# A change to a kernel

A Trainium2 kernel in raw Bass. Each change is traced through the code before it is run; then its result is given, and at the end why.

## The inputs

From the reference program:

~~~python
kernel_name = 'mk_adaln_ffn_d1_seqx_r4_8bed85'
~~~

The reference program's inputs, by name, type and shape:

~~~text
x: float32 [64, 64, 1024]
cond_128: float32 [64, 128]
fside_S_0: float32 [64]
L0_cond_weight: float32 [64, 16, 9]
L0_cond_c_weight: float32 [64, 128]
L0_ffn_gate: float32 [8, 16]
L0_ffn_kernel: float32 [1024, 1024]
L0_ffn_bias: float32 [1024]
L0_ffn_lora_A: float32 [16, 32, 1024]
L0_ffn_lora_B: float32 [16, 1024, 32]
L0_ffn_lora_A_shared: float32 [32, 1024]
L0_ffn_lora_B_shared: float32 [1024, 32]
~~~

## The kernel

This version passes the check below.

~~~python
import numpy as np
import concourse.bass as bass
from concourse import mybir
from contextlib import ExitStack
F32 = mybir.dt.float32
F32R = mybir.dt.float32r
ALU = mybir.AluOpType
ACT = mybir.ActivationFunctionType
AX = mybir.AxisListType
P = 128
NS, C, L = 64, 64, 1024
D = 1024
G, CG, TAPS = 4, 16, 9
CD = 128
NL, R = 16, 32
NB = 8
SB = NS // NB
J = 8
CL, CH = 4, 4
M = L // J
MB = M + 1
HALO = TAPS // 2
KC = 8
TT = SB * C // P
NG = SB * G
CHUNKS = 8
XSTART = [0, 16, 32, 48, 65, 81, 97, 113, MB]
XHALF = 528
XSTAGE = 17 * NG
CONVS = 2 * G
CBANKS = 3
R8 = 8
RQ = R // R8
STACK = 3 * R
POOL_X = (0, 2, 4, 6)
def adaln_ffn(nc, x, cond, cond_bias, conv_w, cond_w, gate, kern, bias,
              lora_a, lora_b, lora_as, lora_bs, out):
    b_scratch = nc.dram_tensor("b_scratch", [2, NB, R, D], F32, kind="Internal").ap()
    x_v = x.rearrange("n (g ch cl) l -> (n g) ch cl l", g=G, ch=CH)
    out_v = out.rearrange("n (g ch cl) l -> (n g) ch cl l", g=G, ch=CH)
    kern_v = kern.rearrange("(ma mm jh jl) d -> ma jh mm (jl d)", ma=4, mm=32, jh=4)
    la_v = lora_a.rearrange("n (r q) l -> (n r) q l", q=RQ)
    ctx = ExitStack()
    with ctx:
        def sb(name, shape, dt=F32):
            return ctx.enter_context(nc.sbuf_tensor(name, shape, dt))
        def ps(name, shape):
            return ctx.enter_context(nc.psum_tensor(name, shape, F32))
        def sem(name):
            return ctx.enter_context(nc.semaphore(name))
        def early(*specs):
            with ExitStack() as own:
                return [own.enter_context(nc.sbuf_tensor(*s)) for s in specs]
        la, lb = early(("la", [P, RQ, L], F32), ("lb", [P, NL, J, R], F32))
        lb_ord, be = early(("lb_ord", [P, J * RQ, NL, R8], F32), ("be", [P, RQ, D], F32R))
        w_hi = sb("w_hi", [P, KC, D], F32R)
        bs_rep, = early(("bs_rep", [P, J, 3, R], F32))
        w_raw, = early(("w_raw", [P, KC, D], F32))
        w_lo = sb("w_lo", [P, KC, D], F32R)
        la_lo, = early(("la_lo", [P, KC, RQ, P], F32R))
        y_hi = sb("y_hi", [P, KC * CL * CH, NG], F32R)
        y_lo = sb("y_lo", [P, KC * CL * CH, NG], F32R)
        x_hi = sb("x_hi", [P, G, MB, SB], F32R)
        x_lo = sb("x_lo", [P, G, MB, SB], F32R)
        x_in = sb("x_in", [P, CL, L + 2 * HALO])
        la_hi, = early(("la_hi", [P, KC, RQ, P], F32R))
        lbt, = early(("lbt", [P, RQ, D], F32))
        res = sb("res", [P, CL, D])
        t_hi = sb("t_hi", [P, 2, G, P], F32R)
        t_lo = sb("t_lo", [P, 2, G, P], F32R)
        x_stage = sb("x_stage", [P, 2, XSTAGE])
        cond_nat, cw_nat, cond_t, cw_rep, gmix_st = early(
            ("cond_nat", [NS, CD], F32), ("cw_nat", [C, CD], F32), ("cond_t", [CD, NS], F32),
            ("cw_rep", [P, G, P], F32), ("gmix_st", [P, 2, NB * R8], F32R))
        y_add = sb("y_add", [P, 2, 512])
        y_stage = sb("y_stage", [P, 2, 512])
        as_st, = early(("as_st", [P, L], F32R))
        bias_all = sb("bias_all", [P, D])
        a_eff = sb("a_eff", [P, NB, KC, R])
        taps, = early(("taps", [P, C, 2 * J], F32))
        b_cur = sb("b_cur", [P, D], F32R)
        as_rep, = early(("as_rep", [P, L], F32))
        ax_st = sb("ax_st", [P, 512], F32R)
        ax_sum = sb("ax_sum", [R, 512])
        bs_st, = early(("bs_st", [P, D], F32R))
        a_cur = sb("a_cur", [P, KC, 2, R], F32R)
        bs_nat = sb("bs_nat", [P, J, R])
        sb("bs_st_rest", [P, 256])
        ctx_all = sb("ctx_all", [P, G, NS])
        ident = sb("ident", [P, P])
        gate_nat = sb("gate_nat", [NB, NL])
        gate_rep = sb("gate_rep", [NB, NL, R8])
        diag = sb("diag", [P, R8])
        gmix = sb("gmix", [P, NB, R8])
        bias_nat = sb("bias_nat", [G, CG])
        bias_col = sb("bias_col", [P, G])
        bias_rep = sb("bias_rep", [G, P])
        main = [ps(f"main{i}", [P, D]) for i in range(2)]
        conv = [ps(f"conv{i}", [P, 512]) for i in range(CBANKS)]
        rank = ps("rank", [P, 512])
        taps_zero, halo_zero, ident_ready = sem("taps_zero"), sem("halo_zero"), sem("ident_ready")
        taps_in, ctx_in, bs_in, as_in = sem("taps_in"), sem("ctx_in"), sem("bs_in"), sem("as_in")
        gate_cp = sem("gate_cp")
        gate_in, la_in = sem("gate_in"), [sem(f"la_in{ma}") for ma in range(4)]
        lb_in = [sem(f"lb_in{h}") for h in range(2)]
        kern_in = [sem(f"kern_in{ma}") for ma in range(4)]
        gmix_hi, gmix_lo = sem("gmix_hi"), sem("gmix_lo")
        bias_in, cbias_in = sem("bias_in"), sem("cbias_in")
        thi_done, tlo_done = sem("thi_done"), sem("tlo_done")
        gate_tr, bias_rep_done, bcol_done = sem("gate_tr"), sem("bias_rep_done"), sem("bcol_done")
        ctx_tr, ctx_cp, ctx_mm, ctx_done = sem("ctx_tr"), sem("ctx_cp"), sem("ctx_mm"), sem("ctx_done")
        bs_cp, bs_tr, bs_hi, bs_lo = sem("bs_cp"), sem("bs_tr"), sem("bs_hi"), sem("bs_lo")
        as_hi, as_lo = sem("as_hi"), sem("as_lo")
        w_mm, w_sum, whi_done, wlo_done = sem("w_mm"), sem("w_sum"), sem("whi_done"), [sem(f"wlo_done{i}") for i in range(2)]
        diag_done, gmix_done = sem("diag_done"), sem("gmix_done")
        lahi_done, lalo_done, lb_ordered = sem("lahi_done"), sem("lalo_done"), sem("lb_ordered")
        a_mm, a_done = sem("a_mm"), sem("a_done")
        lb_tr, lbt_done, be_mm = sem("lb_tr"), sem("lbt_done"), sem("be_mm")
        be_hi, be_lo, be_out = sem("be_hi"), sem("be_lo"), sem("be_out")
        x_first = [sem(f"x_first{i}") for i in range(2)]
        x_loaded, xt_done, xhi_done, xlo_done = sem("x_loaded"), sem("xt_done"), sem("xhi_done"), sem("xlo_done")
        xlo_pool = sem("xlo_pool")
        conv_ready, conv_free, y_turned = sem("conv_ready"), sem("conv_free"), sem("y_turned")
        yhi_done, ylo_done = sem("yhi_done"), sem("ylo_done")
        ylo_own = sem("ylo_own")
        ahi_done, acur_done, b_loaded = sem("ahi_done"), sem("acur_done"), sem("b_loaded")
        ax_ready, ax_half, ax_summed = sem("ax_ready"), sem("ax_half"), sem("ax_summed")
        axhi_done, axlo_done = sem("axhi_done"), sem("axlo_done")
        tile_done, main_free = sem("tile_done"), sem("main_free")
        res_ready = sem("res_ready")
        stored = [sem(f"stored{c}") for c in range(TT)]
        block = ctx.enter_context(nc.Block())
        def y_part(y, mh, g):
            return y[:, mh * 64:(mh + 1) * 64, :].rearrange("p q (n g) -> p q n g", g=G)[:, :, :, g]
        def y_turn(i):
            return y_stage[:, i % 2, :].rearrange("p (q n) -> p q n", n=SB)
        def x_chunk(t, c):
            m0, m1 = XSTART[c], XSTART[c + 1]
            return t[:, :, m0:m1, :].rearrange("p g m n -> p m g n")
        def x_turn(c):
            m = XSTART[c + 1] - XSTART[c]
            return x_stage[:, c % 2, 0:m * NG].rearrange("p (m n g) -> p m g n", n=SB, g=G)
        def toeplitz(t, i):
            at = (J - 1 - i % J) * CG
            return t[:, i // J, :, at:at + CG].rearrange("p g (l h) -> p g l h", h=CH)
        def toeplitz_in(i):
            return taps[:, :, i].rearrange("p (g h l) -> p g l h", g=G, h=CH)
        def bs_cols(t, h):
            return t.rearrange("q (p j) -> q j p", j=J)[:, 4 * h:4 * h + 4, :]
        def bs_turned(t):
            return t.rearrange("q (j p) -> q j p", j=4)
        def a_out(k):
            return main[k // 4][:, (k % 4) * 256:(k % 4 + 1) * 256]
        def la_chunk(k):
            return (la[:, :, (k // 2) * 256:(k // 2 + 1) * 256]
                    .rearrange("p q (m h l) -> p q h m l", h=4, l=2)[:, :, :, :, k % 2])
        def la_turned(t, k):
            return t[:, k, :, :].rearrange("p q (h m) -> p q h m", h=4)
        def ordered(t, jl):
            return t.rearrange("p (q l h m) -> p q l h m", l=2, h=4, m=32)[:, :, jl]
        def natural(t, jl):
            return t.rearrange("p (q m h l) -> p q h m l", m=32, h=4, l=2)[:, :, :, :, jl]
        def lb_part(n4):
            ns = slice(4 * n4, 4 * n4 + 4)
            return (lb_ord[:, :, ns, :].rearrange("p (j q) n r -> p n j q r", q=RQ),
                    lb[:, ns, :, :].rearrange("p n j (r q) -> p n j q r", q=RQ))
        def w_bank(m):
            return rank if m < 8 else conv[(m - 8) % CBANKS]
        def y_split(b, i):
            if i % G == 3:
                return ylo_own, b * 2 + (i // G + 1)
            return ylo_done, b * (CONVS - 2) + (i + 1 - i // G)
        def x_split(b, c):
            if not isinstance(b, int):
                return xlo_done, (b - 1) * CHUNKS + (c + 1 + CHUNKS - len(POOL_X))
            if c in POOL_X:
                return xlo_pool, sum(1 for i in POOL_X if i <= c)
            return xlo_done, c + 1 - sum(1 for i in POOL_X if i <= c)
        def load_x(eng, b):
            for ch in range(CH):
                rows = x_v[bass.ds(b * NG, NG), ch, :, :]
                eng.dma_start(x_in[ch * NG:(ch + 1) * NG, :, HALO:HALO + L], rows).then_inc(x_loaded, 16)
        @block.sync
        def _(sp):
            sp.dma_start(gate_nat[:, :], gate).then_inc(gate_in, 16)
            for ma in range(4):
                cols = slice(ma * 256, (ma + 1) * 256)
                sp.dma_start(la[:, :, cols], la_v[:, :, cols]).then_inc(la_in[ma], 16)
                if ma == 1:
                    sp.dma_start(cond_nat[:, :], cond).then_inc(ctx_in, 16)
                    sp.dma_start(cw_nat[:, :], cond_w).then_inc(ctx_in, 16)
                    sp.dma_start(bs_nat[:, :, :], lora_bs.rearrange("(p j) r -> p j r", j=J)).then_inc(bs_in, 16)
                    sp.dma_start(bias_nat[:, :], cond_bias.rearrange("(g c) -> g c", g=G)).then_inc(cbias_in, 16)
            def load_first(half):
                at, end = ((0, XHALF), (XHALF, L))[half]
                for ch in range(CH):
                    sp.dma_start(x_in[ch * NG:(ch + 1) * NG, :, HALO + at:HALO + end],
                                 x_v[0:NG, ch, :, at:end]).then_inc(x_first[half], 16)
            load_first(0)
            sp.wait_ge(taps_zero, 1)
            for j in range(J):
                sp.dma_start(taps[j:P:J, :, J - 1 - j:J - 1 - j + TAPS],
                             conv_w.rearrange("o c k -> c o k")).then_inc(taps_in, 16)
            load_first(1)
            for h in range(2):
                ns = slice(8 * h, 8 * h + 8)
                sp.dma_start(lb[:, ns, :, :].rearrange("p n j r -> p n (j r)"),
                             lora_b[ns].rearrange("n (p j) r -> p n (j r)", j=J)).then_inc(lb_in[h], 16)
            for q in range(3):
                sp.dma_start(as_rep[q * R:(q + 1) * R, :], lora_as).then_inc(as_in, 16)
            sp.wait_ge(bs_tr, 1)
            for ma in range(4):
                for jh in range(4):
                    sp.dma_start(w_raw[jh * 32:(jh + 1) * 32, 2 * ma:2 * ma + 2, :].rearrange("m j d -> m (j d)"),
                                 kern_v[ma, jh]).then_inc(kern_in[ma], 16)
            for q in range(RQ):
                sp.wait_ge(be_hi, 2 * q + 2)
                sp.wait_ge(be_lo, 2 * q + 2)
                for h in range(2):
                    sp.dma_start(b_scratch[h].rearrange("b (r q) d -> (b r) q d", q=RQ)[:, q, :],
                                 be[h * 64:(h + 1) * 64, q, :].bitcast(F32)).then_inc(be_out, 16)
            sp.wait_ge(w_mm, 2 * KC)
            sp.dma_start(bias_all[:, :], bias.partition_broadcast(P)).then_inc(bias_in, 16)
            sp.wait_ge(be_out, 16 * 2 * RQ)
            def load_b(b):
                for q, part in enumerate((0, 1, 0)):
                    sp.dma_start(b_cur[q * R:(q + 1) * R, :].bitcast(F32).rearrange("r (a d) -> r a d", a=1),
                                 b_scratch[part, bass.ds(b, 1), :, :].rearrange("a r d -> r a d")).then_inc(b_loaded, 16)
            def store(b):
                for cl in range(TT):
                    sp.wait_ge(main_free, b * TT + (cl + 3))
                    for ch in range(CH):
                        sp.dma_start(out_v[bass.ds(b * NG, NG), ch, cl, :],
                                     res[ch * NG:(ch + 1) * NG, cl, :]).then_inc(stored[cl], 16)
            sp.wait_ge(tlo_done, 2 * J)
            load_b(0)
            sp.wait_ge(res_ready, TT)
            sp.wait_ge(xt_done, CHUNKS)
            load_x(sp, 1)
            store(0)
            with sp.Fori(1, NB - 1) as b:
                sp.wait_ge(tile_done, b * TT)
                load_b(b)
                sp.wait_ge(res_ready, b * TT + TT)
                sp.wait_ge(xt_done, b * CHUNKS + CHUNKS)
                load_x(sp, b + 1)
                store(b)
            sp.wait_ge(tile_done, (NB - 1) * TT)
            load_b(NB - 1)
            store(NB - 1)
            for cl in range(TT):
                sp.wait_ge(stored[cl], 16 * CH * NB)
        @block.gpsimd
        def _(pool):
            nc.gpsimd.memset(ident[:, :], 0.0).then_inc(ident_ready, 1)
            nc.gpsimd.memset(x_in[:, :, 0:HALO], 0.0).then_inc(halo_zero, 1)
            nc.gpsimd.memset(x_in[:, :, HALO + L:], 0.0).then_inc(halo_zero, 1)
            pool.wait_ge(ident_ready, 1)
            nc.gpsimd.affine_select(out=ident[:, :], in_=ident[:, :], compare_op=ALU.not_equal, fill=1.0,
                                    base=0, pattern=[[-1, P]], channel_multiplier=1).then_inc(ident_ready, 1)
            pool.wait_ge(bs_in, 16)
            nc.gpsimd.tensor_copy(bs_rep[:, :, :, :], bs_nat[:, :, :].unsqueeze(2).broadcast_to([P, J, 3, R])).then_inc(bs_cp, 1)
            for c in POOL_X:
                pool.wait_ge(xhi_done, c + 1)
                nc.gpsimd.tensor_tensor(x_chunk(x_lo, c), x_turn(c), x_chunk(x_hi, c).bitcast(F32),
                                        ALU.subtract).then_inc(xlo_pool, 1)
            def a_lo(b):
                pool.wait_ge(ahi_done, b + 1)
                nc.gpsimd.tensor_tensor(
                    a_cur[:, :, 1, :].rearrange("p (a k) r -> p a k r", a=1),
                    a_eff[:, bass.ds(b, 1), :, :],
                    a_cur[:, :, 0, :].bitcast(F32).rearrange("p (a k) r -> p a k r", a=1),
                    ALU.subtract).then_inc(acur_done, 1)
            def y_los(b):
                for i in range(CONVS):
                    mh, g = i // G, i % G
                    if g == 3:
                        continue
                    pool.wait_ge(yhi_done, b * CONVS + (i + 1))
                    nc.gpsimd.tensor_tensor(y_part(y_lo, mh, g), y_turn(i),
                                            y_part(y_hi, mh, g).bitcast(F32), ALU.subtract).then_inc(ylo_done, 1)
            def residual(cl):
                nc.gpsimd.tensor_tensor(res[:, cl, :], x_in[:, cl, HALO:HALO + L], bias_all[:, :],
                                        ALU.add).then_inc(res_ready, 1)
            y_los(0)
            for k in range(0, KC, 2):
                pool.wait_ge(whi_done, k + 1)
                nc.gpsimd.tensor_tensor(w_lo[:, k, :], w_raw[:, k, :], w_hi[:, k, :].bitcast(F32),
                                        ALU.subtract).then_inc(wlo_done[0], 1)
                if k == 4:
                    a_lo(0)
            pool.wait_ge(bias_in, 16)
            pool.wait_ge(be_mm, 2 * RQ)
            for cl in range(TT):
                residual(cl)
            with pool.Fori(1, NB) as b:
                a_lo(b)
                y_los(b)
                pool.wait_ge(x_loaded, b * 64)
                for cl in range(TT):
                    pool.wait_ge(stored[cl], b * 64)
                    residual(cl)
        @block.scalar
        def _(act):
            def xhi(b, c):
                if c == 0 and not isinstance(b, int):
                    act.wait_ge(conv_ready, b * CONVS)
                act.wait_ge(xt_done, b * CHUNKS + (c + 1))
                nc.scalar.activation(x_chunk(x_hi, c), x_turn(c), ACT.Copy).then_inc(xhi_done, 1)
            def yhi(b, i):
                act.wait_ge(y_turned, b * CONVS + (i + 1))
                nc.scalar.activation(y_part(y_hi, i // G, i % G), y_turn(i), ACT.Copy).then_inc(yhi_done, 1)
            def ahi(b):
                nc.scalar.activation(a_cur[:, :, 0, :].rearrange("p (a k) r -> p a k r", a=1),
                                     a_eff[:, bass.ds(b, 1), :, :], ACT.Copy).then_inc(ahi_done, 1)
            def ax_hi(b):
                act.wait_ge(ax_ready, b + 1)
                nc.scalar.activation(ax_sum[:, :], rank[R:2 * R, :], ACT.Copy).then_inc(ax_half, 1)
                act.wait_ge(ax_summed, b + 1)
                for q in range(2):
                    nc.scalar.activation(ax_st[q * R:(q + 1) * R, :], ax_sum[:, :], ACT.Copy).then_inc(axhi_done, 1)
            def whi(k):
                act.wait_ge(w_sum, 2 * k + 2)
                nc.scalar.activation(w_hi[:, k, :], w_raw[:, k, :], ACT.Copy).then_inc(whi_done, 1)
            act.wait_ge(gmix_done, 1)
            nc.scalar.activation(gmix_st[:, 0, :], gmix[:, :, :].rearrange("p b r -> p (b r)"), ACT.Copy).then_inc(gmix_hi, 1)
            for k in range(KC):
                if k % 2 == 0:
                    act.wait_ge(la_in[k // 2], 16)
                nc.scalar.activation(la_turned(la_hi, k), la_chunk(k), ACT.Copy).then_inc(lahi_done, 1)
            act.wait_ge(bs_tr, 1)
            for h in range(2):
                nc.scalar.activation(bs_cols(bs_st[0:STACK, :], h), bs_turned(conv[1 + h][0:STACK, :]),
                                     ACT.Copy).then_inc(bs_hi, 1)
            def t_his(i0, i1):
                for i in range(i0, i1):
                    nc.scalar.activation(toeplitz(t_hi, i), toeplitz_in(i), ACT.Copy).then_inc(thi_done, 1)
            def a_copies(k0, k1):
                for k in range(k0, k1):
                    act.wait_ge(a_mm, (k | 1) + 1)
                    nc.scalar.activation(a_eff[:, :, k, :].rearrange("p b (r q) -> p q b r", q=RQ),
                                         a_out(k).rearrange("p (q b r) -> p q b r", q=RQ, b=NB), ACT.Copy).then_inc(a_done, 1)
            xhi(0, 0)
            xhi(0, 1)
            act.wait_ge(taps_in, 16 * J)
            t_his(0, J)
            xhi(0, 2)
            xhi(0, 3)
            t_his(J, 2 * J)
            xhi(0, 4)
            xhi(0, 5)
            a_copies(0, 4)
            xhi(0, 6)
            yhi(0, 0)
            xhi(0, 7)
            yhi(0, 1)
            a_copies(4, KC)
            act.wait_ge(lalo_done, KC)
            for i in range(4):
                yhi(0, 2 + i)
                act.wait_ge(lb_in[i // 2], 16)
                dst, src = lb_part(i)
                nc.scalar.activation(dst, src, ACT.Copy).then_inc(lb_ordered, 1)
            act.wait_ge(as_in, 48)
            for jl in range(2):
                nc.scalar.activation(ordered(as_st[0:STACK, :], jl), natural(as_rep[0:STACK, :], jl),
                                     ACT.Copy).then_inc(as_hi, 1)
            def lb_copy(q):
                act.wait_ge(lb_tr, q + 1)
                nc.scalar.activation(lbt[:, q, :].rearrange("s (p j) -> s j p", j=J),
                                     main[q % 2][:, :].rearrange("s (j p) -> s j p", j=J), ACT.Copy).then_inc(lbt_done, 1)
            yhi(0, 6)
            lb_copy(0)
            yhi(0, 7)
            for q in range(1, RQ):
                lb_copy(q)
            for i in range(2 * RQ):
                act.wait_ge(be_mm, i + 1)
                nc.scalar.activation(be[0:64, i // 2, (i % 2) * 512:(i % 2 + 1) * 512],
                                     conv[i % CBANKS][0:NB * R8, :], ACT.Copy).then_inc(be_hi, 1)
                if i % 2 == 1 and i < 7:
                    whi(i // 2)
            whi(3)
            act.wait_ge(be_out, 16 * 2 * RQ)
            whi(4)
            whi(5)
            act.wait_ge(w_mm, 2 * KC)
            act.wait_ge(a_done, KC)
            ahi(0)
            whi(6)
            whi(7)
            ax_hi(0)
            with act.Fori(1, NB) as b:
                for c in range(CHUNKS):
                    xhi(b, c)
                act.wait_ge(ax_ready, b)
                ahi(b)
                act.wait_ge(tile_done, b * TT)
                for i in range(CONVS):
                    yhi(b, i)
                ax_hi(b)
        @block.vector
        def _(dve):
            dve.sem_inc(main_free, 2)
            dve.sem_inc(conv_free, CONVS)
            def xturn(b, c):
                if isinstance(b, int):
                    if c % 4 == 0:
                        dve.wait_ge(x_first[c // 4], 64)
                elif c == 0:
                    dve.wait_ge(x_loaded, b * 64)
                if c >= 2:
                    dve.wait_ge(*x_split(b, c - 2))
                elif not isinstance(b, int):
                    dve.wait_ge(*x_split(b, c - 2))
                m = XSTART[c + 1] - XSTART[c]
                blocks = x_in[:, :, :].rearrange("p c (m j) -> p m c j", j=J)[:, XSTART[c]:XSTART[c + 1]]
                nc.vector.transpose(x_stage[:, c % 2, 0:m * NG].rearrange("p (m s) -> p m s", s=NG),
                                    blocks).then_inc(xt_done, 1)
            def xlo(b, c):
                dve.wait_ge(xhi_done, b * CHUNKS + (c + 1))
                nc.vector.tensor_tensor(x_chunk(x_lo, c), x_turn(c), x_chunk(x_hi, c).bitcast(F32),
                                        ALU.subtract).then_inc(xlo_done, 1)
            def x_steps(b, c0, c1):
                for c in range(c0, c1):
                    xturn(b, c)
                    if c > c0:
                        xlo(b, c - 1)
                xlo(b, c1 - 1)
            def y_steps(b, between=()):
                def turn(i):
                    if i >= 2 or not isinstance(b, int):
                        dve.wait_ge(*(y_split(b, i - 2) if i >= 2 else y_split(b - 1, i - 2 + CONVS)))
                    dve.wait_ge(conv_free, b * CONVS + (i + 1 + CONVS))
                    src = y_add[:, i % 2, :].rearrange("p (a m n) -> p a n m", a=2, n=SB)
                    dst = y_stage[:, i % 2, :].rearrange("p (a q n) -> p a n q", a=2, n=SB)
                    nc.vector.transpose(dst, src).then_inc(y_turned, 1)
                def split(i):
                    dve.wait_ge(yhi_done, b * CONVS + (i + 1))
                    mh, g = i // G, i % G
                    nc.vector.tensor_tensor(y_part(y_lo, mh, g), y_turn(i), y_part(y_hi, mh, g).bitcast(F32),
                                            ALU.subtract).then_inc(ylo_own, 1)
                for i in range(CONVS):
                    g = i % G
                    dve.wait_ge(conv_ready, b * CONVS + (i + 1))
                    if i >= 2 or not isinstance(b, int):
                        dve.wait_ge(y_turned, b * CONVS + (i - 1))
                    term = ctx_all[:, g, bass.ds(b * SB, SB)].unsqueeze(1).broadcast_to([P, 64, SB])
                    nc.vector.tensor_tensor(y_add[:, i % 2, :].rearrange("p (m n) -> p m n", n=SB),
                                            conv[i % CBANKS][:, :].rearrange("p (m n) -> p m n", n=SB),
                                            term, ALU.add).then_inc(conv_free, 1)
                    if i >= 1:
                        turn(i - 1)
                    if i == G:
                        split(G - 1)
                    if i < len(between):
                        between[i]()
                turn(CONVS - 1)
                split(CONVS - 1)
            def ax_steps(b):
                dve.wait_ge(ax_half, b + 1)
                nc.vector.tensor_tensor(ax_sum[:, :], rank[0:R, :], ax_sum[:, :], ALU.add).then_inc(ax_summed, 1)
                dve.wait_ge(axhi_done, b * 2 + 2)
                nc.vector.tensor_tensor(ax_st[2 * R:STACK, :], ax_sum[:, :],
                                        ax_st[0:R, :].bitcast(F32), ALU.subtract).then_inc(axlo_done, 1)
            def finish(b, cl):
                dve.wait_ge(tile_done, b * TT + (cl + 1))
                dve.wait_ge(res_ready, b * TT + (cl + 1))
                nc.vector.tensor_tensor(res[:, cl, :], main[cl % 2][:, :], res[:, cl, :],
                                        ALU.add).then_inc(main_free, 1)
            nc.vector.memset(taps[:, :, :], 0.0).then_inc(taps_zero, 1)
            dve.wait_ge(ident_ready, 2)
            nc.vector.tensor_reduce(diag[:, :], ident[:, :].rearrange("p (n r) -> p r n", r=R8), AX.X, ALU.add).then_inc(diag_done, 1)
            dve.wait_ge(gate_in, 16)
            nc.vector.tensor_copy(gate_rep[:, :, :], gate_nat[:, :].unsqueeze(2).broadcast_to([NB, NL, R8])).then_inc(gate_cp, 1)
            dve.wait_ge(diag_done, 1)
            dve.wait_ge(gate_tr, 1)
            nc.vector.tensor_tensor(gmix[:, :, :], diag[:, :].unsqueeze(1).broadcast_to([P, NB, R8]),
                                    rank[:, P:P + NB].unsqueeze(2).broadcast_to([P, NB, R8]), ALU.mult).then_inc(gmix_done, 1)
            dve.wait_ge(gmix_hi, 1)
            nc.vector.tensor_tensor(gmix_st[:, 1, :], gmix[:, :, :].rearrange("p b r -> p (b r)"),
                                    gmix_st[:, 0, :].bitcast(F32), ALU.subtract).then_inc(gmix_lo, 1)
            def la_los(k0, k1):
                for k in range(k0, k1):
                    dve.wait_ge(lahi_done, k + 1)
                    nc.vector.tensor_tensor(la_turned(la_lo, k), la_chunk(k), la_turned(la_hi, k).bitcast(F32),
                                            ALU.subtract).then_inc(lalo_done, 1)
            dve.wait_ge(cbias_in, 16)
            nc.vector.tensor_copy(bias_rep[:, :].rearrange("g (j l h) -> g j l h", j=J, l=CL),
                                  bias_nat[:, :].rearrange("g (h l) -> g l h", l=CL)
                                  .unsqueeze(1).broadcast_to([G, J, CL, CH])).then_inc(bias_rep_done, 1)
            la_los(0, KC)
            dve.wait_ge(ctx_tr, 1)
            nc.vector.tensor_copy(cond_t[:, :], rank[:, 0:NS]).then_inc(ctx_cp, 1)
            for g in range(G):
                nc.vector.tensor_copy(
                    cw_rep[:, g, :].rearrange("p (j l h) -> p j l h", j=J, l=CL),
                    rank[:, NS + g * CG:NS + (g + 1) * CG].rearrange("p (h l) -> p l h", l=CL)
                    .unsqueeze(1).broadcast_to([P, J, CL, CH])).then_inc(ctx_cp, 1)
            dve.wait_ge(halo_zero, 2)
            xturn(0, 0)
            xturn(0, 1)
            dve.wait_ge(bs_hi, 2)
            for h in range(2):
                rows = slice(R, 2 * R)
                nc.vector.tensor_tensor(bs_cols(bs_st[rows, :], h), bs_turned(conv[1 + h][rows, :]),
                                        bs_cols(bs_st[rows, :], h).bitcast(F32), ALU.subtract).then_inc(bs_lo, 1)
            xlo(0, 1)
            dve.wait_ge(ctx_mm, 1)
            nc.vector.tensor_copy(bias_col[:, :], rank[:, P + NB:P + NB + G]).then_inc(bcol_done, 1)
            dve.wait_ge(bcol_done, 1)
            nc.vector.tensor_tensor(ctx_all[:, :, :], conv[0][:, 0:G * NS].rearrange("p (g n) -> p g n", g=G),
                                    bias_col[:, :].unsqueeze(2).broadcast_to([P, G, NS]), ALU.add).then_inc(ctx_done, 1)
            def t_los(i0, i1):
                for i in range(i0, i1):
                    dve.wait_ge(thi_done, i + 1)
                    nc.vector.tensor_tensor(toeplitz(t_lo, i), toeplitz_in(i), toeplitz(t_hi, i).bitcast(F32),
                                            ALU.subtract).then_inc(tlo_done, 1)
            xturn(0, 2)
            xturn(0, 3)
            t_los(0, J)
            xlo(0, 3)
            t_los(J, 2 * J)
            def xstep(c):
                xturn(0, c)
                if c % 2 == 0 and c > 4:
                    xlo(0, c - 1)
            xstep(4)
            xstep(5)
            y_steps(0, between=(lambda: xstep(6), lambda: xstep(7), lambda: xlo(0, 7)))
            for jl in range(2):
                dve.wait_ge(as_hi, jl + 1)
                nc.vector.tensor_tensor(ordered(as_st[2 * R:STACK, :], jl), natural(as_rep[2 * R:STACK, :], jl),
                                        ordered(as_st[2 * R:STACK, :], jl).bitcast(F32), ALU.subtract).then_inc(as_lo, 1)
            def w_lo_odd(k):
                dve.wait_ge(whi_done, k + 1)
                nc.vector.tensor_tensor(w_lo[:, k, :], w_raw[:, k, :], w_hi[:, k, :].bitcast(F32),
                                        ALU.subtract).then_inc(wlo_done[1], 1)
            def w_add(m):
                k, half = m // 2, slice((m % 2) * 512, (m % 2 + 1) * 512)
                dve.wait_ge(kern_in[k // 2], 64)
                dve.wait_ge(w_mm, m + 1)
                nc.vector.tensor_tensor(w_raw[:, k, half], w_bank(m)[:, :], w_raw[:, k, half], ALU.add).then_inc(w_sum, 1)
            for i in range(2 * RQ):
                w_add(i)
                dve.wait_ge(be_hi, i + 1)
                half = slice((i % 2) * 512, (i % 2 + 1) * 512)
                nc.vector.tensor_tensor(be[64:P, i // 2, half], conv[i % CBANKS][0:NB * R8, :],
                                        be[0:64, i // 2, half].bitcast(F32), ALU.subtract).then_inc(be_lo, 1)
                if i == 5:
                    w_lo_odd(1)
            for m in range(8, 12):
                w_add(m)
            w_lo_odd(3)
            for m in range(12, 16):
                w_add(m)
            w_lo_odd(5)
            w_lo_odd(7)
            ax_steps(0)
            with dve.Fori(1, NB) as b:
                finish(b - 1, 0)
                x_steps(b, 0, 3)
                finish(b - 1, 1)
                x_steps(b, 3, 6)
                finish(b - 1, 2)
                x_steps(b, 6, CHUNKS)
                finish(b - 1, 3)
                y_steps(b)
                ax_steps(b)
            for cl in range(TT):
                finish(NB - 1, cl)
        @block.tensor
        def _(pe):
            mm = nc.tensor.matmul
            pe.wait_ge(ident_ready, 2)
            pe.wait_ge(gate_cp, 1)
            mm(rank[:, P:P + NB], gate_rep[:, :, :].rearrange("b n r -> b (n r)"), ident[0:NB, 0:NB],
               start=True, stop=True).then_inc(gate_tr, 1)
            def mix_a(k):
                pe.wait_ge(lalo_done, k + 1)
                for q in range(RQ):
                    for a, part in ((la_hi, 0), (la_hi, 1), (la_lo, 0)):
                        last = mm(a_out(k)[:, q * 64:(q + 1) * 64], a[:, k, q, :], gmix_st[:, part, :],
                                  start=a is la_hi and part == 0, stop=a is la_lo)
                last.then_inc(a_mm, 1)
            pe.wait_ge(gmix_lo, 1)
            for k in range(4):
                mix_a(k)
            pe.wait_ge(ctx_in, 32)
            nc.tensor.transpose(rank[:, 0:NS], cond_nat[:, :], ident[0:NS, 0:NS])
            nc.tensor.transpose(rank[:, NS:NS + C], cw_nat[:, :], ident[0:C, 0:C])
            pe.wait_ge(bias_rep_done, 1)
            nc.tensor.transpose(rank[:, P + NB:P + NB + G], bias_rep[:, :], ident[0:G, 0:G]).then_inc(ctx_tr, 1)
            mix_a(4)
            pe.wait_ge(bs_cp, 1)
            for j in range(J):
                last = nc.tensor.transpose(conv[1 + j // 4][0:STACK, (j % 4) * P:(j % 4 + 1) * P],
                                           bs_rep[:, j, :, :].rearrange("p a r -> p (a r)"), ident[:, :])
            last.then_inc(bs_tr, 1)
            mix_a(5)
            pe.wait_ge(ctx_cp, 1 + G)
            for g in range(G):
                last = mm(conv[0][:, g * NS:(g + 1) * NS], cw_rep[:, g, :], cond_t[:, :], start=True, stop=True)
            last.then_inc(ctx_mm, 1)
            mix_a(6)
            mix_a(7)
            def convolve(b, between={}):
                for i in range(CONVS):
                    mh, g = i // G, i % G
                    if isinstance(b, int) and b == 0:
                        if g == 0:
                            pe.wait_ge(*x_split(0, 4 * mh + 2))
                            pe.wait_ge(*x_split(0, 4 * mh + 3))
                    elif i == 0:
                        pe.wait_ge(xlo_done, b * CHUNKS + (CHUNKS - len(POOL_X)))
                    before = i - CBANKS if i >= CBANKS else (6, 7, 5)[i] - CONVS
                    pe.wait_ge(conv_free, b * CONVS + (before + 1 + CONVS))
                    n = 0
                    for w in range(2):
                        rows = slice(mh * 64 + w, mh * 64 + w + 64)
                        for lhs, rhs in ((t_hi, x_hi), (t_hi, x_lo), (t_lo, x_hi)):
                            last = mm(conv[i % CBANKS][:, :], lhs[:, w, g, :],
                                      rhs[:, g, rows, :].rearrange("p m n -> p (m n)"), start=n == 0, stop=n == 5)
                            n += 1
                    last.then_inc(conv_ready, 1)
                    if i in between:
                        between[i]()
            def turn_b(q):
                if q == 0:
                    pe.wait_ge(lb_ordered, 4)
                if q < 2:
                    pe.wait_ge(a_done, KC)
                else:
                    pe.wait_ge(lbt_done, q - 1)
                for j in range(J):
                    t = nc.tensor.transpose(main[q % 2][:, j * P:(j + 1) * P],
                                            lb_ord[:, j * RQ + q, :, :].rearrange("p n r -> p (n r)"), ident[:, :])
                t.then_inc(lb_tr, 1)
            def mix_b(i):
                pe.wait_ge(lbt_done, i // 2 + 1)
                if i < CBANKS:
                    pe.wait_ge(conv_free, 2 * CONVS)
                else:
                    pe.wait_ge(be_lo, i - CBANKS + 1)
                mm(conv[i % CBANKS][0:NB * R8, :], gmix[:, :, :].rearrange("p b r -> p (b r)"),
                   lbt[:, i // 2, (i % 2) * 512:(i % 2 + 1) * 512], start=True, stop=True).then_inc(be_mm, 1)
            def merge(m):
                if 1 <= m < 8:
                    pe.wait_ge(w_sum, m)
                elif 8 <= m < 8 + CBANKS:
                    pe.wait_ge(be_lo, 2 * RQ)
                elif m >= 8 + CBANKS:
                    pe.wait_ge(w_sum, m - CBANKS + 1)
                mm(w_bank(m)[:, :], as_st[0:STACK, (m // 2) * P:(m // 2 + 1) * P],
                   bs_st[0:STACK, (m % 2) * 512:(m % 2 + 1) * 512], start=True, stop=True).then_inc(w_mm, 1)
            pe.wait_ge(tlo_done, 2 * J)
            pe.wait_ge(ctx_done, 1)
            pe.wait_ge(bs_lo, 2)
            convolve(0, between={6: lambda: turn_b(0), 7: lambda: turn_b(1)})
            turn_b(2)
            turn_b(3)
            pe.wait_ge(as_lo, 2)
            for i in range(2 * RQ):
                mix_b(i)
                merge(i)
            def dense(b, cl, k):
                yh = y_hi[:, (k * CL + cl) * CH:(k * CL + cl + 1) * CH, :].rearrange("p h s -> p (h s)")
                yl = y_lo[:, (k * CL + cl) * CH:(k * CL + cl + 1) * CH, :].rearrange("p h s -> p (h s)")
                for lhs, rhs, first in ((yh, w_hi, True), (yh, w_lo, False), (yl, w_hi, False)):
                    for h in range(2):
                        mm(main[cl % 2][:, h * 512:(h + 1) * 512], lhs, rhs[:, k, h * 512:(h + 1) * 512],
                           start=k == 0 and first, stop=False)
            def lowrank(b, cl):
                for h in range(2):
                    last = mm(main[cl % 2][:, h * 512:(h + 1) * 512], ax_st[0:STACK, cl * P:(cl + 1) * P],
                              b_cur[0:STACK, h * 512:(h + 1) * 512], start=False, stop=True)
                last.then_inc(tile_done, 1)
            def with_a(b):
                pe.wait_ge(acur_done, b + 1)
                for kk in range(KC):
                    lhs = a_cur[:, kk, :, :].rearrange("p a r -> p (a r)")
                    for y in (y_hi, y_lo):
                        last = mm(rank[0:2 * R, :], lhs, y[:, kk * 16:(kk + 1) * 16, :].rearrange("p q s -> p (q s)"),
                                  start=kk == 0 and y is y_hi, stop=kk == KC - 1 and y is y_lo)
                last.then_inc(ax_ready, 1)
            def tokens(b):
                first = isinstance(b, int) and b == 0
                pe.wait_ge(*y_split(b, 2))
                pe.wait_ge(*y_split(b, 3))
                pe.wait_ge(main_free, b * TT + 2)
                for k in range(4):
                    if first:
                        for m in ((8, 9, 10), (11, 12, 13), (14, 15), ())[k]:
                            merge(m)
                        pe.wait_ge(wlo_done[k % 2], k // 2 + 1)
                    dense(b, 0, k)
                    dense(b, 1, k)
                pe.wait_ge(*y_split(b, 6))
                pe.wait_ge(*y_split(b, 7))
                with_a(b)
                for cl in range(2):
                    for k in range(4, KC):
                        if first and cl == 0:
                            pe.wait_ge(wlo_done[k % 2], k // 2 + 1)
                        dense(b, cl, k)
                    if cl == 0:
                        pe.wait_ge(axlo_done, b + 1)
                        pe.wait_ge(b_loaded, b * 48 + 48)
                    lowrank(b, cl)
                for cl in range(2, TT):
                    pe.wait_ge(main_free, b * TT + (cl + 1))
                    for k in range(KC):
                        dense(b, cl, k)
                    lowrank(b, cl)
            pe.wait_ge(lbt_done, RQ)
            tokens(0)
            convolve(1)
            with pe.Fori(1, NB - 1) as b:
                tokens(b)
                convolve(b + 1)
            tokens(NB - 1)
_INS = ['x', 'cond_128', 'fside_S_0', 'L0_cond_weight', 'L0_cond_c_weight', 'L0_ffn_gate', 'L0_ffn_kernel',
        'L0_ffn_bias', 'L0_ffn_lora_A', 'L0_ffn_lora_B', 'L0_ffn_lora_A_shared', 'L0_ffn_lora_B_shared']
def kernel(**inputs):
    import concourse.bacc as bacc
    from concourse.bass_utils import run_bass_kernel_spmd
    nc = bacc.Bacc("TRN2", target_bir_lowering=False, num_devices=1)
    arrays, args = {}, []
    for name in _INS:
        a = np.ascontiguousarray(inputs[name])
        arrays[f"in_{name}"] = a
        args.append(nc.dram_tensor(f"in_{name}", a.shape, mybir.dt.from_np(a.dtype), kind="ExternalInput").ap())
    args.append(nc.dram_tensor("out", (NS, C, L), F32, kind="ExternalOutput").ap())
    adaln_ffn(nc, *args)
    r = run_bass_kernel_spmd(nc, [arrays], core_ids=[0])
    return r.results[0]["out"]
~~~

## The check

Each version is built for the chip and then run in the instruction-level simulator with its race detector on. The run must end, and the outputs must be finite and agree with the reference within bounds. A version can fail by a data race, a semaphore race, a deadlock, NaN or inf, wrong values, a read of memory that it has not written, or a refusal by the build. The simulator fills memory that was never written with NaN and refuses most reads of bytes that still belong to an earlier tile. The race detector takes semaphore waits and drains, with what follows from them, as order. Queue order serves between TensorE's matmuls and transposes, except in the row-tile case below; on another engine it does not order a compute instruction's write after an earlier compute instruction's read, whatever the distance. It also counts as data races, when nothing orders them, two engines on one PSUM bank and 32-partition quadrant, reads included; two matmuls from different row tiles of one tiling mode into one bank and quadrant; and two Pool instructions in which different Q7 cores both read or both write the same 16 partitions, the cores being counted from each operand's start partition. A wait on an engine's compute instruction covers its earlier compute instructions. Most reads of SBUF or PSUM bytes last written under another tensor's name are refused, padding included.

## Change 1, to the kernel above

~~~diff
--- before.py
+++ after.py
@@ -57,21 +57,20 @@
         bs_rep, = early(("bs_rep", [P, J, 3, R], F32))
         w_raw, = early(("w_raw", [P, KC, D], F32))
         w_lo = sb("w_lo", [P, KC, D], F32R)
-        la_lo, = early(("la_lo", [P, KC, RQ, P], F32R))
         y_hi = sb("y_hi", [P, KC * CL * CH, NG], F32R)
         y_lo = sb("y_lo", [P, KC * CL * CH, NG], F32R)
         x_hi = sb("x_hi", [P, G, MB, SB], F32R)
         x_lo = sb("x_lo", [P, G, MB, SB], F32R)
         x_in = sb("x_in", [P, CL, L + 2 * HALO])
-        la_hi, = early(("la_hi", [P, KC, RQ, P], F32R))
+        la_ord, = early(("la_ord", [P, KC, RQ, P], F32))
         lbt, = early(("lbt", [P, RQ, D], F32))
         res = sb("res", [P, CL, D])
         t_hi = sb("t_hi", [P, 2, G, P], F32R)
         t_lo = sb("t_lo", [P, 2, G, P], F32R)
         x_stage = sb("x_stage", [P, 2, XSTAGE])
-        cond_nat, cw_nat, cond_t, cw_rep, gmix_st = early(
+        cond_nat, cw_nat, cond_t, cw_rep = early(
             ("cond_nat", [NS, CD], F32), ("cw_nat", [C, CD], F32), ("cond_t", [CD, NS], F32),
-            ("cw_rep", [P, G, P], F32), ("gmix_st", [P, 2, NB * R8], F32R))
+            ("cw_rep", [P, G, P], F32))
         y_add = sb("y_add", [P, 2, 512])
         y_stage = sb("y_stage", [P, 2, 512])
         as_st, = early(("as_st", [P, L], F32R))
@@ -104,7 +103,6 @@
         gate_in, la_in = sem("gate_in"), [sem(f"la_in{ma}") for ma in range(4)]
         lb_in = [sem(f"lb_in{h}") for h in range(2)]
         kern_in = [sem(f"kern_in{ma}") for ma in range(4)]
-        gmix_hi, gmix_lo = sem("gmix_hi"), sem("gmix_lo")
         bias_in, cbias_in = sem("bias_in"), sem("cbias_in")
         thi_done, tlo_done = sem("thi_done"), sem("tlo_done")
         gate_tr, bias_rep_done, bcol_done = sem("gate_tr"), sem("bias_rep_done"), sem("bcol_done")
@@ -113,7 +111,7 @@
         as_hi, as_lo = sem("as_hi"), sem("as_lo")
         w_mm, w_sum, whi_done, wlo_done = sem("w_mm"), sem("w_sum"), sem("whi_done"), [sem(f"wlo_done{i}") for i in range(2)]
         diag_done, gmix_done = sem("diag_done"), sem("gmix_done")
-        lahi_done, lalo_done, lb_ordered = sem("lahi_done"), sem("lalo_done"), sem("lb_ordered")
+        la_ordered, lb_ordered = sem("la_ordered"), sem("lb_ordered")
         a_mm, a_done = sem("a_mm"), sem("a_done")
         lb_tr, lbt_done, be_mm = sem("lb_tr"), sem("lbt_done"), sem("be_mm")
         be_hi, be_lo, be_out = sem("be_hi"), sem("be_lo"), sem("be_out")
@@ -165,7 +163,9 @@
             return (lb_ord[:, :, ns, :].rearrange("p (j q) n r -> p n j q r", q=RQ),
                     lb[:, ns, :, :].rearrange("p n j (r q) -> p n j q r", q=RQ))
         def w_bank(m):
-            return rank if m < 8 else conv[(m - 8) % CBANKS]
+            if m < 8:
+                return main[m % 4 // 2][:, (m % 2) * 512:(m % 2 + 1) * 512]
+            return (rank, *conv)[m % 4][:, :]
         def y_split(b, i):
             if i % G == 3:
                 return ylo_own, b * 2 + (i // G + 1)
@@ -322,12 +322,10 @@
             def whi(k):
                 act.wait_ge(w_sum, 2 * k + 2)
                 nc.scalar.activation(w_hi[:, k, :], w_raw[:, k, :], ACT.Copy).then_inc(whi_done, 1)
-            act.wait_ge(gmix_done, 1)
-            nc.scalar.activation(gmix_st[:, 0, :], gmix[:, :, :].rearrange("p b r -> p (b r)"), ACT.Copy).then_inc(gmix_hi, 1)
             for k in range(KC):
                 if k % 2 == 0:
                     act.wait_ge(la_in[k // 2], 16)
-                nc.scalar.activation(la_turned(la_hi, k), la_chunk(k), ACT.Copy).then_inc(lahi_done, 1)
+                nc.scalar.activation(la_turned(la_ord, k), la_chunk(k), ACT.Copy).then_inc(la_ordered, 1)
             act.wait_ge(bs_tr, 1)
             for h in range(2):
                 nc.scalar.activation(bs_cols(bs_st[0:STACK, :], h), bs_turned(conv[1 + h][0:STACK, :]),
@@ -355,12 +353,17 @@
             xhi(0, 7)
             yhi(0, 1)
             a_copies(4, KC)
-            act.wait_ge(lalo_done, KC)
-            for i in range(4):
-                yhi(0, 2 + i)
+            def lb_part_copy(i):
                 act.wait_ge(lb_in[i // 2], 16)
                 dst, src = lb_part(i)
                 nc.scalar.activation(dst, src, ACT.Copy).then_inc(lb_ordered, 1)
+            yhi(0, 2)
+            lb_part_copy(0)
+            yhi(0, 3)
+            lb_part_copy(1)
+            lb_part_copy(2)
+            yhi(0, 4)
+            lb_part_copy(3)
             act.wait_ge(as_in, 48)
             for jl in range(2):
                 nc.scalar.activation(ordered(as_st[0:STACK, :], jl), natural(as_rep[0:STACK, :], jl),
@@ -369,17 +372,18 @@
                 act.wait_ge(lb_tr, q + 1)
                 nc.scalar.activation(lbt[:, q, :].rearrange("s (p j) -> s j p", j=J),
                                      main[q % 2][:, :].rearrange("s (j p) -> s j p", j=J), ACT.Copy).then_inc(lbt_done, 1)
-            yhi(0, 6)
-            lb_copy(0)
-            yhi(0, 7)
-            for q in range(1, RQ):
+            yhi(0, 5)
+            for q in range(2):
                 lb_copy(q)
+                yhi(0, 6 + q)
+            lb_copy(2)
+            lb_copy(3)
             for i in range(2 * RQ):
                 act.wait_ge(be_mm, i + 1)
                 nc.scalar.activation(be[0:64, i // 2, (i % 2) * 512:(i % 2 + 1) * 512],
                                      conv[i % CBANKS][0:NB * R8, :], ACT.Copy).then_inc(be_hi, 1)
-                if i % 2 == 1 and i < 7:
-                    whi(i // 2)
+                if i in (2, 4, 6):
+                    whi(i // 2 - 1)
             whi(3)
             act.wait_ge(be_out, 16 * 2 * RQ)
             whi(4)
@@ -477,19 +481,10 @@
             dve.wait_ge(gate_tr, 1)
             nc.vector.tensor_tensor(gmix[:, :, :], diag[:, :].unsqueeze(1).broadcast_to([P, NB, R8]),
                                     rank[:, P:P + NB].unsqueeze(2).broadcast_to([P, NB, R8]), ALU.mult).then_inc(gmix_done, 1)
-            dve.wait_ge(gmix_hi, 1)
-            nc.vector.tensor_tensor(gmix_st[:, 1, :], gmix[:, :, :].rearrange("p b r -> p (b r)"),
-                                    gmix_st[:, 0, :].bitcast(F32), ALU.subtract).then_inc(gmix_lo, 1)
-            def la_los(k0, k1):
-                for k in range(k0, k1):
-                    dve.wait_ge(lahi_done, k + 1)
-                    nc.vector.tensor_tensor(la_turned(la_lo, k), la_chunk(k), la_turned(la_hi, k).bitcast(F32),
-                                            ALU.subtract).then_inc(lalo_done, 1)
             dve.wait_ge(cbias_in, 16)
             nc.vector.tensor_copy(bias_rep[:, :].rearrange("g (j l h) -> g j l h", j=J, l=CL),
                                   bias_nat[:, :].rearrange("g (h l) -> g l h", l=CL)
                                   .unsqueeze(1).broadcast_to([G, J, CL, CH])).then_inc(bias_rep_done, 1)
-            la_los(0, KC)
             dve.wait_ge(ctx_tr, 1)
             nc.vector.tensor_copy(cond_t[:, :], rank[:, 0:NS]).then_inc(ctx_cp, 1)
             for g in range(G):
@@ -540,15 +535,17 @@
                 k, half = m // 2, slice((m % 2) * 512, (m % 2 + 1) * 512)
                 dve.wait_ge(kern_in[k // 2], 64)
                 dve.wait_ge(w_mm, m + 1)
-                nc.vector.tensor_tensor(w_raw[:, k, half], w_bank(m)[:, :], w_raw[:, k, half], ALU.add).then_inc(w_sum, 1)
+                nc.vector.tensor_tensor(w_raw[:, k, half], w_bank(m), w_raw[:, k, half], ALU.add).then_inc(w_sum, 1)
             for i in range(2 * RQ):
-                w_add(i)
+                if i >= 1:
+                    w_add(i - 1)
                 dve.wait_ge(be_hi, i + 1)
                 half = slice((i % 2) * 512, (i % 2 + 1) * 512)
                 nc.vector.tensor_tensor(be[64:P, i // 2, half], conv[i % CBANKS][0:NB * R8, :],
                                         be[0:64, i // 2, half].bitcast(F32), ALU.subtract).then_inc(be_lo, 1)
-                if i == 5:
+                if i == 6:
                     w_lo_odd(1)
+            w_add(7)
             for m in range(8, 12):
                 w_add(m)
             w_lo_odd(3)
@@ -577,13 +574,12 @@
             mm(rank[:, P:P + NB], gate_rep[:, :, :].rearrange("b n r -> b (n r)"), ident[0:NB, 0:NB],
                start=True, stop=True).then_inc(gate_tr, 1)
             def mix_a(k):
-                pe.wait_ge(lalo_done, k + 1)
+                pe.wait_ge(la_ordered, k + 1)
                 for q in range(RQ):
-                    for a, part in ((la_hi, 0), (la_hi, 1), (la_lo, 0)):
-                        last = mm(a_out(k)[:, q * 64:(q + 1) * 64], a[:, k, q, :], gmix_st[:, part, :],
-                                  start=a is la_hi and part == 0, stop=a is la_lo)
+                    last = mm(a_out(k)[:, q * 64:(q + 1) * 64], la_ord[:, k, q, :],
+                              gmix[:, :, :].rearrange("p b r -> p (b r)"), start=True, stop=True)
                 last.then_inc(a_mm, 1)
-            pe.wait_ge(gmix_lo, 1)
+            pe.wait_ge(gmix_done, 1)
             for k in range(4):
                 mix_a(k)
             pe.wait_ge(ctx_in, 32)
@@ -645,24 +641,26 @@
                 mm(conv[i % CBANKS][0:NB * R8, :], gmix[:, :, :].rearrange("p b r -> p (b r)"),
                    lbt[:, i // 2, (i % 2) * 512:(i % 2 + 1) * 512], start=True, stop=True).then_inc(be_mm, 1)
             def merge(m):
-                if 1 <= m < 8:
-                    pe.wait_ge(w_sum, m)
-                elif 8 <= m < 8 + CBANKS:
+                if m < 4:
+                    pe.wait_ge(lbt_done, RQ)
+                elif m < 8 or m >= 12:
+                    pe.wait_ge(w_sum, m - 3)
+                elif m > 8:
                     pe.wait_ge(be_lo, 2 * RQ)
-                elif m >= 8 + CBANKS:
-                    pe.wait_ge(w_sum, m - CBANKS + 1)
-                mm(w_bank(m)[:, :], as_st[0:STACK, (m // 2) * P:(m // 2 + 1) * P],
+                mm(w_bank(m), as_st[0:STACK, (m // 2) * P:(m // 2 + 1) * P],
                    bs_st[0:STACK, (m % 2) * 512:(m % 2 + 1) * 512], start=True, stop=True).then_inc(w_mm, 1)
             pe.wait_ge(tlo_done, 2 * J)
             pe.wait_ge(ctx_done, 1)
             pe.wait_ge(bs_lo, 2)
-            convolve(0, between={6: lambda: turn_b(0), 7: lambda: turn_b(1)})
+            convolve(0, between={5: lambda: turn_b(0), 6: lambda: turn_b(1)})
             turn_b(2)
             turn_b(3)
             pe.wait_ge(as_lo, 2)
             for i in range(2 * RQ):
                 mix_b(i)
-                merge(i)
+                if i >= 1:
+                    merge(i - 1)
+            merge(7)
             def dense(b, cl, k):
                 yh = y_hi[:, (k * CL + cl) * CH:(k * CL + cl + 1) * CH, :].rearrange("p h s -> p (h s)")
                 yl = y_lo[:, (k * CL + cl) * CH:(k * CL + cl + 1) * CH, :].rearrange("p h s -> p (h s)")
@@ -690,7 +688,7 @@
                 pe.wait_ge(main_free, b * TT + 2)
                 for k in range(4):
                     if first:
-                        for m in ((8, 9, 10), (11, 12, 13), (14, 15), ())[k]:
+                        for m in ((8,), (9, 10, 11), (12, 13), (14, 15))[k]:
                             merge(m)
                         pe.wait_ge(wlo_done[k % 2], k // 2 + 1)
                     dense(b, 0, k)
@@ -712,7 +710,7 @@
                     for k in range(KC):
                         dense(b, cl, k)
                     lowrank(b, cl)
-            pe.wait_ge(lbt_done, RQ)
+            pe.wait_ge(w_sum, 8)
             tokens(0)
             convolve(1)
             with pe.Fori(1, NB - 1) as b:
~~~

### Trace

1. Hunks in order.
- SBUF: `la_lo`, `la_hi` and `gmix_st` go; `la_ord` (F32, 16384 bytes) takes the place of `la_hi`, so it shares bytes with `lbt` and `res`.
- Semaphores: `gmix_hi`, `gmix_lo`, `lahi_done` and `lalo_done` go; `la_ordered` comes.
- `w_bank`: m<8 now uses the four banks of `main`; m>=8 uses `(rank, *conv)[m % 4]`.
- ACT: no gmix split; one `la` copy per k; `wait_ge(lalo_done, KC)` goes; `lb_part` copies, `yhi` and `lb_copy` are interleaved anew; `whi(0..2)` come at i=2,4,6.
- DVE: no `la_los`; `w_add` lags one trip; `w_lo_odd(1)` at i=6.
- PE: `mix_a` is one F32 matmul per q; waits in `merge` change; turns move to convs 5 and 6; merges lag one; merges in `tokens(0)` are regrouped; `lbt_done` gives way to `w_sum, 8`.

2. Operands of `mix_a`. `la_ord[:, k, q, :]` is [128,128] F32 and gmix flattened is [128,64] F32, giving 64 columns at `q*64`. The unchanged `mix_b` also multiplies F32 by F32. Each matmul is its own start/stop group, so clearing the bank's written bits loses no partial sum. PE waits `gmix_done` for gmix and `la_ordered, k + 1` for the copy. Both operands are written first.

3. Does losing `lalo_done` expose `la`, whose bytes `lb_ord` overwrites? The only readers now are the eight ACT copies, and ACT queue order would not order the later write. `a_copies(4, KC)` waits a_mm 8, which PE raises after `wait_ge(la_ordered, 8)`. The `lb_part_copy` calls come after it, so the chain orders them.

4. `la_ord` against `lbt`: `lb_copy(0)` waits lb_tr 1, raised by PE after all of `mix_a`. A wait on a PE instruction covers its earlier ones. `res` is written after be_mm 8. `y_hi` no longer lies over `la_lo`, so its early writes lose a hazard. The old `gmix_st` bytes lie under `y_add` and are not used before it.

5. Early `rank` traffic: the gate column is read by the DVE multiply that raises `gmix_done`, and PE waits for it before the transposes into `rank`. The later read into `bias_col` precedes ctx_done, which PE waits for before `convolve(0)`. Thus `merge(8)` into `rank` needs no wait of its own.

6. Could turning B after conv 5 deadlock? `turn_b(0)` needs lb_ordered 4, hence ACT past `yhi(0, 4)`, hence y_turned 5. DVE does turn(4) in trip i=5 after conv_ready 6, which conv 5 has raised already. `yhi(0, 6)` needs y_turned 7, hence conv 7, issued after `turn_b(1)`; that turn needs only a_done 8 and lb_ordered 4. `turn_b(2)` needs lbt_done 1 and `turn_b(3)` needs 2, both from copies that ACT reaches. No cycle.

7. The mix/merge loop.
- PE order is mix0, mix1, merge0, mix2, merge1, up to mix7, merge6, merge7. DVE trip 0 waits be_hi 1 only; trip 1 does `w_add(0)`, needing w_mm 1 from merge0.
- Middle: mix_b(5) needs be_lo 3 from trip 2, which first does `w_add(1)`, from merge1, already issued. `merge(4)` needs w_sum 1.
- ACT at i=4: `whi(1)` needs w_sum 4, which is `w_add(3)` in DVE trip 4, before that trip's be_hi wait. At i=6, `whi(2)` needs w_sum 6, likewise `w_add(5)` in trip 6.
- Last: `merge(7)` needs w_sum 4, and `w_add(7)` follows the loop. It runs through.

8. Banks of `main`: merges 0..3 wait lbt_done 4, so the ACT reads are over. Merges 4..7 wait w_sum m-3, the add of the same bank four earlier. `tokens(0)` comes after w_sum 8, so `dense` finds every add from `main` finished.

9. Banks for m>=8: 8 rank, 9 conv0, 10 conv1, 11 conv2, 12 rank, 13 conv0, 14 conv1, 15 conv2. Merges 9..11 wait be_lo 8. Merge 12 waits w_sum 9, 13 waits 10, 14 waits 11 and 15 waits 12. So far each reuse follows the add that read the bank.

10. Who next writes these banks after the last add? For conv, `convolve(1)` follows the PE wait `wlo_done[1]` 4 at k=7, raised by `w_lo_odd(7)`, after `w_add(15)` on DVE. That closes conv. For rank, the next writer is `with_a(0)`: `mm(rank[0:2 * R, :], ...)`. Does it wait for `w_add(12)`, which reads `rank` and raises w_sum to 13?
- PE direct waits before `with_a(0)`: w_sum at most 12 (merge 15); be_lo 8 (merges 9..11), raised on DVE before `w_add(7)`; wlo_done[0] 2; wlo_done[1] 2; main_free 2; y splits. wlo_done[1] 2 is `w_lo_odd(3)`, placed on DVE before `for m in range(12, 16)`. The y splits are older still.
- `acur_done, 1` comes from Pool's `a_lo(0)`, after whi_done 5 (w_sum 10) and ahi_done 1. ACT does `ahi(0)` after `whi(5)`, whose wait is w_sum 12, and after w_mm 16, which is a PE count. `whi(6)`, the first ACT wait needing w_sum 14, comes after `ahi(0)`.
- No chain reaches 13. The next possible ones, wlo_done[1] 3 at k=5 and axlo_done, come after `with_a(0)`.

11. In the old code `rank` held merges 0..7 only, and w_sum 8 was reached long before `with_a`. Now the DVE read of `rank` for m=12 and the PE write of rows 0..63 share bytes, bank and quadrants 0 and 1, with nothing between them. In time the add likely runs early, since PE still issues merges and dense products, so values may come out right. The detector counts order by waits, however. The Trainium skill's PSUM page likewise asks for semaphores by bank and quadrant, as the hardware does not arbitrate.

12. Weighing: the memory reuse, the loops and the operands hold up; no deadlock or wrong sum shows. The one fault is the unordered pair `w_add(12)` reading `rank` and `with_a(0)` overwriting it. The missing order is the same on every schedule. The forecast is a data race on the `rank` bank.

Verdict before the run: it fails with a data race (chance of passing: 8 in 100).

### Result

The version failed with a data race.

~~~text
PsumBankConflict: PSUM bank conflict (core 0): PE WRITE(rank) and the earlier DVE READ(rank) both use PSUM bank 7, partitions 0-31, and nothing orders them: the earlier instruction is DVE instruction #85 and engine PE is only synchronized with DVE instructions through #84.
Prior Instruction I-835 : DVE TensorTensor wait:S[w_mm]>=13 out=[dt.float32@w_raw_set+6144:[[8192, 128], [1, 512]]] in=[dt.float32@rank_set:[[512, 128], [1, 512]], dt.float32@w_raw_set+6144:[[8192, 128], [1, 512]]] op=AluOpType.add  update:S[w_sum]++1
Current Instruction I-1371 :  PE Matmult wait:S[acur_done]>=1 out=[dt.float32@rank_set:[[512, 64], [1, 512]]] in=[dt.float32r@y_hi_set:[[4096, 128], [1, 512]], dt.float32r@a_cur_set:[[512, 128], [1, 64]]] start_tensor_calc=True stop_tensor_calc=False tile_size=(128, 64) tile_position=(0, 0) 
~~~

## Trying a fix

Step 10 found this fault. The read at `w_mm` 13 is `w_add(12)`; the write at `acur_done` 1 is `with_a(0)`'s first matmul, over `rank` in bank 7. DVE #85 exceeds PE's #84. Repair: PE waits for `w_sum` 13 before block 0's `with_a`; later blocks inherit it.

~~~diff
--- before.py
+++ after.py
@@ -696,4 +696,6 @@
                 pe.wait_ge(*y_split(b, 6))
                 pe.wait_ge(*y_split(b, 7))
+                if first:
+                    pe.wait_ge(w_sum, 13)
                 with_a(b)
                 for cl in range(2):
~~~

The thirteenth increment of `w_sum` belongs to `w_add(12)`, so its read of `rank` ends before the overwrite. A deadlock is unlikely: `merge(12)` was issued at k=2, and `w_lo_odd(3)`, ahead of that add, needs only `whi(3)` and eight adds. The conv banks stay covered by `wlo_done[1]` 4 before `convolve(1)`. The remaining risk is a second race that this first stop hid, perhaps over reused SBUF bytes; none shows in the printed waits. Chance of passing: 90 in 100.

The patched version passed the check.

The run confirms that the wait for `w_sum` 13 orders `w_add(12)` before `with_a(0)`; the patched version was not run on a chip. It cures the fault with exactly the order needed, and gives up only a start of `with_a(0)` before that add has ended. ACT could wait instead, before `ahi(0)`. "needs only `whi(3)` and eight adds" is short: `w_lo_odd(3)` also stands behind `w_add(8)` to `w_add(11)`, twelve in all.

## Why change 1 failed

Two engines on one PSUM bank and quadrant must be ordered. The rule stands in the check's text and on the Trainium skill's PSUM page, which says that the hardware neither arbitrates nor stalls, so an overlap on a chip would raise a collision or corrupt data. The passing kernel kept `rank` for m<8, and `merge(11)` waited w_sum 9, so PE had covered those reads before `with_a(0)`.

The trace in hindsight. The forecast was right, and step 10 decided it. The patched version's pass supports steps 6 and 7 on deadlock and steps 3, 4, 8 and 9 on reuse, under the check; it settles nothing about a chip.

To carry over. When work is dealt to other PSUM banks, find for each bank and quadrant the last access by one engine and the next by another, and check that the later one's waits, direct or through other engines, reach the earlier one.
